# Expert-page pipeline: slot layout with buffer-reuse constraints, per-unit issue order on three engines, a third transposed-page buffer, and deeper rotation in the final normalisation

A Trainium2 kernel in raw Bass, reviewed for correctness before it was run.

## The reference

~~~python
import numpy as np
import jax
import jax.numpy as jnp
def _softmax(x, axis=-1):
    return jax.nn.softmax(x, axis=axis)
def _gelu(x):
    return jax.nn.gelu(x, approximate=True)
def _silu(x):
    return jax.nn.silu(x)
def _sigmoid(x):
    return jax.nn.sigmoid(x)
def _layernorm(x, axis=-1, eps=1e-05):
    m = jnp.mean(x, axis=axis, keepdims=True)
    v = jnp.var(x, axis=axis, keepdims=True)
    return (x - m) / jnp.sqrt(v + eps)
def _scatter_add(tgt, idx, src, axis=0):
    return tgt.at[idx].add(src)
def _segment_sum(src, seg, n):
    return jax.ops.segment_sum(src, seg, n)
kernel_name = 'mk_seq_postln_d1_jaxref_r8_0fd8a5'
def setup_inputs(seed: int=0):
    np.random.seed(seed)
    _w = jnp.asarray
    def _L0_attn_setup():
        import jax, jax.numpy as jnp
        import numpy as np
        D_MODEL = 128
        D_STATE = 16
        LN_EPS = 1e-05
        def _layernorm(x, w, b):
            mu = jnp.mean(x, axis=-1, keepdims=True)
            var = jnp.mean(jnp.square(x - mu), axis=-1, keepdims=True)
            return (x - mu) * jax.lax.rsqrt(var + LN_EPS) * w + b
        key = jax.random.key(seed)
        ks = jax.random.split(key, 12)
        B, S, D, N = (8, 512, D_MODEL, D_STATE)
        sD = 1.0 / np.sqrt(D)
        sN = 1.0 / np.sqrt(N)
        return {'x': jax.random.normal(ks[0], (B, S, D), dtype=jnp.float32), 'Ws': jax.random.uniform(ks[1], (N, D), jnp.float32, -sD, sD), 'bs': jax.random.uniform(ks[2], (N,), jnp.float32, -sD, sD), 'Wi': jax.random.uniform(ks[3], (N, D), jnp.float32, -sD, sD), 'bi': jax.random.uniform(ks[4], (N,), jnp.float32, -sD, sD), 'Wo': jax.random.uniform(ks[5], (D, N), jnp.float32, -sN, sN), 'bo': jax.random.uniform(ks[6], (D,), jnp.float32, -sN, sN), 'Wg': jax.random.uniform(ks[7], (D, D), jnp.float32, -sD, sD), 'bg': jax.random.uniform(ks[8], (D,), jnp.float32, -sD, sD), 'ln_w': jnp.ones((D,), jnp.float32), 'ln_b': jnp.zeros((D,), jnp.float32), 'A': jax.random.normal(ks[9], (N, N), dtype=jnp.float32) * 0.01}
    _L0_attn_in = _L0_attn_setup()
    def _L0_ffn_setup():
        import jax, jax.numpy as jnp
        import numpy as np
        from jax import lax
        D = 128
        H = 176
        E = 8
        K = 2
        ROUTER_SCALE = 1.0
        def _expert(x, w1, b1, w3, b3, w2, b2):
            h = jax.nn.silu((x @ w1 + b1) * (x @ w3 + b3))
            return h @ w2 + b2
        key = jax.random.key(seed)
        ks = jax.random.split(key, 16)
        s = 0.02
        inp = {'x': jax.random.normal(ks[0], (2, 256, D), dtype=jnp.float32), 'gate_w': jax.random.normal(ks[1], (E, D), dtype=jnp.float32) * s, 'gate_b': jax.random.normal(ks[2], (E,), dtype=jnp.float32) * s, 'w1': jax.random.normal(ks[3], (E, D, H), dtype=jnp.float32) * s, 'b1': jax.random.normal(ks[4], (E, H), dtype=jnp.float32) * s, 'w3': jax.random.normal(ks[5], (E, D, H), dtype=jnp.float32) * s, 'b3': jax.random.normal(ks[6], (E, H), dtype=jnp.float32) * s, 'w2': jax.random.normal(ks[7], (E, H, D), dtype=jnp.float32) * s, 'b2': jax.random.normal(ks[8], (E, D), dtype=jnp.float32) * s, 'sw1': jax.random.normal(ks[9], (D, H), dtype=jnp.float32) * s, 'sb1': jax.random.normal(ks[10], (H,), dtype=jnp.float32) * s, 'sw3': jax.random.normal(ks[11], (D, H), dtype=jnp.float32) * s, 'sb3': jax.random.normal(ks[12], (H,), dtype=jnp.float32) * s, 'sw2': jax.random.normal(ks[13], (H, D), dtype=jnp.float32) * s, 'sb2': jax.random.normal(ks[14], (D,), dtype=jnp.float32) * s}
        return inp
    _L0_ffn_in = _L0_ffn_setup()
    _d = {'L0_attn_x': _L0_attn_in['x'], 'L0_attn_Ws': _L0_attn_in['Ws'], 'L0_attn_bs': _L0_attn_in['bs'], 'L0_attn_Wi': _L0_attn_in['Wi'], 'L0_attn_bi': _L0_attn_in['bi'], 'L0_attn_Wo': _L0_attn_in['Wo'], 'L0_attn_bo': _L0_attn_in['bo'], 'L0_attn_Wg': _L0_attn_in['Wg'], 'L0_attn_bg': _L0_attn_in['bg'], 'L0_attn_ln_w': _L0_attn_in['ln_w'], 'L0_attn_ln_b': _L0_attn_in['ln_b'], 'L0_attn_A': _L0_attn_in['A'], 'L0_ffn_gate_w': _L0_ffn_in['gate_w'], 'L0_ffn_gate_b': _L0_ffn_in['gate_b'], 'L0_ffn_w1': _L0_ffn_in['w1'], 'L0_ffn_b1': _L0_ffn_in['b1'], 'L0_ffn_w3': _L0_ffn_in['w3'], 'L0_ffn_b3': _L0_ffn_in['b3'], 'L0_ffn_w2': _L0_ffn_in['w2'], 'L0_ffn_b2': _L0_ffn_in['b2'], 'L0_ffn_sw1': _L0_ffn_in['sw1'], 'L0_ffn_sb1': _L0_ffn_in['sb1'], 'L0_ffn_sw3': _L0_ffn_in['sw3'], 'L0_ffn_sb3': _L0_ffn_in['sb3'], 'L0_ffn_sw2': _L0_ffn_in['sw2'], 'L0_ffn_sb2': _L0_ffn_in['sb2']}
    _x0 = _d['L0_attn_x']
    _d['L0_attn_x'] = jax.random.normal(jax.random.fold_in(jax.random.key(seed), 1), (32, 256, 128), dtype=_x0.dtype)
    del _x0
    return _d
def reference(L0_attn_x, L0_attn_Ws, L0_attn_bs, L0_attn_Wi, L0_attn_bi, L0_attn_Wo, L0_attn_bo, L0_attn_Wg, L0_attn_bg, L0_attn_ln_w, L0_attn_ln_b, L0_attn_A, L0_ffn_gate_w, L0_ffn_gate_b, L0_ffn_w1, L0_ffn_b1, L0_ffn_w3, L0_ffn_b3, L0_ffn_w2, L0_ffn_b2, L0_ffn_sw1, L0_ffn_sb1, L0_ffn_sw3, L0_ffn_sb3, L0_ffn_sw2, L0_ffn_sb2):
    def _L0_attn_ref(x, Ws, bs, Wi, bi, Wo, bo, Wg, bg, ln_w, ln_b, A):
        import jax, jax.numpy as jnp
        import numpy as np
        D_MODEL = 128
        D_STATE = 16
        LN_EPS = 1e-05
        def _layernorm(x, w, b):
            mu = jnp.mean(x, axis=-1, keepdims=True)
            var = jnp.mean(jnp.square(x - mu), axis=-1, keepdims=True)
            return (x - mu) * jax.lax.rsqrt(var + LN_EPS) * w + b
        B, S, D = x.shape
        residual = x
        xn = _layernorm(x, ln_w, ln_b)
        u = jnp.einsum('bsd,nd->bsn', xn, Ws) + bs + jnp.einsum('bsd,nd->bsn', xn, Wi) + bi
        h0 = jnp.zeros((B, A.shape[0]), x.dtype)
        def step(h, u_t):
            h = jnp.tanh(h @ A.T + u_t)
            return (h, h)
        _, H = jax.lax.scan(step, h0, jnp.swapaxes(u, 0, 1))
        H = jnp.swapaxes(H, 0, 1)
        out = jnp.einsum('bsn,dn->bsd', H, Wo) + bo
        gate = jax.nn.sigmoid(jnp.einsum('bsd,ed->bse', xn, Wg) + bg)
        return out * gate + residual
    def _L0_ffn_ref(x, gate_w, gate_b, w1, b1, w3, b3, w2, b2, sw1, sb1, sw3, sb3, sw2, sb2):
        import jax, jax.numpy as jnp
        import numpy as np
        from jax import lax
        D = 128
        H = 176
        E = 8
        K = 2
        ROUTER_SCALE = 1.0
        def _expert(x, w1, b1, w3, b3, w2, b2):
            h = jax.nn.silu((x @ w1 + b1) * (x @ w3 + b3))
            return h @ w2 + b2
        shape = x.shape
        xf = x.reshape(-1, D)
        T = xf.shape[0]
        scores = jax.nn.softmax(xf @ gate_w.T, axis=-1)
        biased = scores + gate_b
        _, idx = lax.top_k(biased, K)
        w = jnp.take_along_axis(scores, idx, axis=-1) * ROUTER_SCALE
        rw = jnp.zeros((T, E), dtype=xf.dtype).at[jnp.arange(T)[:, None], idx].add(w)
        h = jax.nn.silu((jnp.einsum('td,edh->teh', xf, w1) + b1) * (jnp.einsum('td,edh->teh', xf, w3) + b3))
        oe = jnp.einsum('teh,ehd->ted', h, w2) + b2
        y = jnp.einsum('te,ted->td', rw, oe)
        z = _expert(xf, sw1, sb1, sw3, sb3, sw2, sb2)
        return (y + z).reshape(shape)
    x = L0_attn_x
    x = _layernorm(x + _L0_attn_ref(x, L0_attn_Ws, L0_attn_bs, L0_attn_Wi, L0_attn_bi, L0_attn_Wo, L0_attn_bo, L0_attn_Wg, L0_attn_bg, L0_attn_ln_w, L0_attn_ln_b, L0_attn_A), axis=-1)
    x = _layernorm(x + _L0_ffn_ref(x, L0_ffn_gate_w, L0_ffn_gate_b, L0_ffn_w1, L0_ffn_b1, L0_ffn_w3, L0_ffn_b3, L0_ffn_w2, L0_ffn_b2, L0_ffn_sw1, L0_ffn_sb1, L0_ffn_sw3, L0_ffn_sb3, L0_ffn_sw2, L0_ffn_sb2), axis=-1)
    return x
_drawn_inputs = setup_inputs
def setup_inputs(seed=0):
    import zlib
    import numpy as np
    out = dict(_drawn_inputs(seed))
    spreads = {'L0_attn_ln_w': (1.0, 0.6), 'L0_attn_ln_b': (0.0, 0.8)}
    factors = {'L0_attn_bs': 8.0,
     'L0_attn_bi': 8.0,
     'L0_attn_bg': 8.0,
     'L0_attn_A': 8.0,
     'L0_ffn_gate_w': 8.0,
     'L0_ffn_gate_b': 8.0,
     'L0_ffn_w1': 8.0,
     'L0_ffn_b1': 8.0,
     'L0_ffn_w3': 8.0,
     'L0_ffn_b3': 8.0,
     'L0_ffn_w2': 8.0,
     'L0_ffn_b2': 29.019,
     'L0_ffn_sw1': 8.0,
     'L0_ffn_sb1': 8.0,
     'L0_ffn_sw3': 8.0,
     'L0_ffn_sb3': 8.0,
     'L0_ffn_sw2': 8.0,
     'L0_ffn_sb2': 15.887}
    for name, (base, spread) in spreads.items():
        noise = np.random.default_rng([zlib.crc32(name.encode()), seed]).standard_normal(out[name].shape)
        drawn = base * np.exp(spread * noise) if base else spread * noise
        out[name] = jnp.asarray(drawn.astype(out[name].dtype))
    for name, factor in factors.items():
        out[name] = (out[name] * factor).astype(out[name].dtype)
    return out
~~~

## The kernel before

This version deadlocked:

~~~text
DeadlockException: Deadlock detected!
simulate(): machine quiescent with 14 timeline(s) still parked — deadlock:
  core 0 I-11666: parked on DeviceAcquire { device: Engine { engine: PE, component: WAIT_STAGE }, role: OTHER, parts: DeviceParts { mask: 65535, mode: 0 } }
  core 0 I-11666: parked on SemWait { wait: SyncWait { sync_type: semaphore, id: 196, ant_name: Some("zb_ready"), wait_mode: sem_ge_imm, wait_value: Some(71), wait_reg: None }, receive_overhead_ns: 29 }
  core 0 I-11668: parked on DeviceAcquire { device: Engine { engine: PE, component: WAIT_STAGE }, role: OTHER, parts: DeviceParts { mask: 65535, mode: 0 } }
  core 0 I-11672: parked on DeviceAcquire { device: Engine { engine: PE, component: WAIT_STAGE }, role: OTHER, parts: DeviceParts { mask: 65535, mode: 0 } }
  core 0 I-12804: parked on SemWait { wait: SyncWait { sync_type: semaphore, id: 198, ant_name: Some("down_ps"), wait_mode: sem_ge_imm, wait_value: Some(71), wait_reg: None }, receive_overhead_ns: 0 }
  core 0 I-3653: parked on SemWait { wait: SyncWait { sync_type: semaphore, id: 201, ant_name: Some("evacuated"), wait_mode: sem_ge_imm, wait_value: Some(70), wait_reg: None }, receive_overhead_ns: 8 }
  core 0 I-5841: parked on SemWait { wait: SyncWait { sync_type: semaphore, id: 200, ant_name: Some("wb_ps"), wait_mode: sem_ge_imm, wait_value: Some(72), wait_reg: None }, receive_overhead_ns: 8 }
[cut]
~~~

Parts that the change does not touch are left out, as marked.

~~~python
import concourse.bass as bass
from concourse import mybir
from contextlib import ExitStack
def rnn_gate_moe_block(nc, x, Ws, bs, Wi, bi, Wo, bo, Wg, bg, ln_w, ln_b, A,
                       gate_w, gate_b, w1, b1, w3, b3, w2, b2, sw1, sb1, sw3, sb3, sw2, sb2, out):
    fp32, bf16, int32 = mybir.dt.float32, mybir.dt.bfloat16, mybir.dt.int32
    ALU, ACT, AX = mybir.AluOpType, mybir.ActivationFunctionType, mybir.AxisListType
    B, S, D = x.shape
    N = A.shape[0]
    E, _, H = w1.shape
    P = 128
    STEPS = 16
    TOK = B * STEPS
    Q = TOK // P
    TILES = S // STEPS
    REST = H - P
    EPS = 1e-5
    FILLER, TAKEN = -2e30, -1e30
    ROUNDER = float(2 ** 23)
    CHUNKS = (8, 8)
    FIRST = [sum(CHUNKS[:c]) for c in range(len(CHUNKS))]
    LAST = [FIRST[c] + CHUNKS[c] - 1 for c in range(len(CHUNKS))]
    PAGE, HALF = 2 * P, 2
    PAGES = [(2 * TOK * t + E * (PAGE - 1)) // PAGE for t in CHUNKS]
    STRIDE = [TOK * t + PAGE for t in CHUNKS]
    ROW = D + 2
    DEST, GAIN = D, D + 1
    SLOTS_OUT = 2 * TOK * TILES
    W1A, W3A, WB, W2A, W2B, WIDE = 0, P, 2 * P, 3 * P, 4 * P, 5 * P
    BIAS = WB + REST
    REST3 = 64
    ONE, LARGE = 64, 64.0
    AT = dict(load=-48, in_stats=-38, in_rstd=-36, in_scale=-30, in_norm=-27, xnT=-19, xnT_out=-17, gate=-14, gate_out=-11, u=-5,
              ho=16, og=19, ogT=21, x1=23, mid_stats=24, mid_rstd=25, mid_norm=29, second=31, x1T=32, x1T_out=34,
              logits=40, logits_out=42, shared=37)
    ROUTE = dict(top=44, tanh=46, exp=48, score=50, best=52, take=54, rank=57, place=59, weigh=60, count=60, table=61, scatter=62)
    PAD_AT, PAGE_AT = 63, 74
    LOOK = 4
    NX, NW, NH, NY, NT, NE, NL, NG, NS = 10, 7, 3, 5, 5, 8, 5, 3, 6
    LATE, HELD_BACK = 10, 4
    STAGES = ("T", "xT", "w3a", "w1a", "wb", "t3a", "za", "t3b", "zb", "silu", "down", "down_too", "out", "send")
    SPARSE = dict(zip(STAGES, (0, 0, 1, 2, 3, 3, 4, 5, 6, 8, 10, 11, 13, 14)))
    MIXED = dict(zip(STAGES, (0, 1, 3, 3, 4, 4, 5, 5, 6, 7, 9, 9, 10, 11)))
    DENSE = dict(zip(STAGES, (0, 0, 1, 1, 1, 1, 1, 1, 1, 1, 3, 3, 3, 4)))
    def event(what, n, after=0):
        k, rest = divmod(n - AT[what] - after, STEPS)
        return k if rest == 0 and 0 <= k < TILES else None
    def pair(what, n):
        k, rest = divmod(n - ROUTE[what], STEPS)
        return k // 2 if rest == 0 and 0 <= k < TILES and k % 2 else None
    def chunk_of(k):
        return max(c for c in range(len(CHUNKS)) if FIRST[c] <= k)
    def closes(b):
        return 2 * b + 1 in LAST
    def lay_out_units():
        start = {}
        for k in range(TILES - HELD_BACK):
            for g in range(2):
                start[STEPS * k + AT["shared"] + 8 * g] = ("shared", k, g)
        j = 0
        for c in range(len(CHUNKS)):
            lo = STEPS * LAST[c] + PAGE_AT
            if c + 1 < len(CHUNKS):
                hi = STEPS * LAST[c + 1] + PAGE_AT
                chain = [n for n in range(lo, STEPS * TILES) if n not in start]
                after = [n for n in range(max(lo, STEPS * TILES), hi) if n not in start]
                early = PAGES[c] - LATE
                for i in range(early):
                    start[chain[i * len(chain) // early]] = ("page", j, c)
                    j += 1
                shared = [("shared", k, g) for k in range(TILES - HELD_BACK, TILES) for g in range(2)]
                units = len(shared) + LATE
                for i in range(units):
# ... lines 74 to 84 left out
    UNITS = lay_out_units()
    UNIT_AT = {unit[0]: u for u, unit in enumerate(UNITS)}
    SHARED_UNIT = {unit[2:4]: u for u, unit in enumerate(UNITS) if unit[1] == "shared"}
    UNIT_OF_PAGE = {unit[2]: u for u, unit in enumerate(UNITS) if unit[1] == "page"}
    BASE_PAGE = [sum(PAGES[:c]) for c in range(len(CHUNKS))]
    HELD = [(STEPS * k + AT["x1T"], STEPS * k + AT["x1T_out"] + 1) for k in range(TILES)]
    HELD += [(STEPS * k + ROUTE["rank"], STEPS * k + ROUTE["place"]) for k in range(1, TILES, 2)]
    HELD += [(STEPS * k + ROUTE["count"], STEPS * k + ROUTE["table"]) for k in LAST]
    def lay_out_stages():
        slots = []
        for n, kind, *rest in UNITS:
            pace = SPARSE if n < STEPS * LAST[0] + PAGE_AT - 1 else MIXED if n < STEPS * LAST[-1] + PAGE_AT else DENSE
            slot = {what: n + pace[what] for what in STAGES}
            if kind == "page":
                step = pace["xT"] - pace["T"]
                if slots:
                    slot["T"] = max(slot["T"], slots[-1]["xT"])
                while any(a < slot["T"] + step and slot["T"] < b or a == slot["T"] for a, b in HELD):
                    slot["T"] += 1
                slot["xT"] = max(slot["xT"], slot["T"] + step)
            if slots:
                old = slots[-1]
                if kind == "shared":
                    slot["T"] = slot["xT"] = old["xT"]
                slot["w3a"] = max(slot["w3a"], old["t3a"], slot["xT"] + (kind == "page"))
                slot["w3a"] = max(slot["w3a"], STEPS * rest[0] + AT["x1T_out"] + 1) if kind == "shared" else slot["w3a"]
                slot["w1a"] = max(slot["w1a"], old["za"], slot["w3a"])
                slot["wb"] = max(slot["wb"], old["zb"])
                slot["wb"] = max(slot["wb"], slot["w1a"])
                slot["t3a"] = max(slot["t3a"], slot["w3a"])
                slot["za"] = max(slot["za"], slot["t3a"], slot["w1a"])
                slot["t3b"] = max(slot["t3b"], slot["wb"], slot["t3a"])
                slot["zb"] = max(slot["zb"], slot["t3b"], slot["za"])
                slot["silu"] = max(slot["silu"], slot["zb"])
                slot["down"] = max(slot["down"], slot["silu"] + 1, old["out"])
                slot["down_too"] = max(slot["down_too"], slot["down"])
                slot["out"] = max(slot["out"], slot["down_too"])
                slot["send"] = max(slot["send"], slot["out"] + 1)
                for what in STAGES:
                    slot[what] = max(slot[what], old[what])
            slots.append(slot)
        return slots
    SLOT = lay_out_stages()
    def stage(what, n):
        return [u for u, slot in enumerate(SLOT) if slot[what] == n]
    def pages_at(what, n):
        return [(u, UNITS[u][2]) for u in stage(what, n) if UNITS[u][1] == "page"]
    def page_start(j):
        return UNITS[UNIT_OF_PAGE[j]][0]
    SUM_AT = {}
    for c in range(len(CHUNKS)):
        done = SLOT[UNIT_OF_PAGE[BASE_PAGE[c] + PAGES[c] - 1]]["send"] + 4
        for i in range(CHUNKS[c]):
            SUM_AT[FIRST[c] + i] = done + (4 * i if c + 1 < len(CHUNKS) else 2 * i)
    SUM_SLOT = {n: k for k, n in SUM_AT.items()}
    SUM_ORDER = sorted(SUM_AT, key=SUM_AT.get)
    TURN = {k: i for i, k in enumerate(SUM_ORDER)}
    def summed(n, after):
        return SUM_SLOT.get(n - after)
    BEGIN, END = -40, max(SUM_AT.values()) + 12
# ... lines 145 to 154 left out
    with ExitStack() as ctx:
        def sb(name, shape, dt=fp32):
            return ctx.enter_context(nc.sbuf_tensor(name, shape, dt))
        def pb(name, shape=(P, TOK)):
            return ctx.enter_context(nc.psum_tensor(name, list(shape), fp32))
        def sem(name):
            return ctx.enter_context(nc.semaphore(name))
        xs = [nc.dram_tensor(f"xs{c}", (E * STRIDE[c] + PAGE, ROW), fp32).ap() for c in range(len(CHUNKS))]
        ys = nc.dram_tensor("ys", (SLOTS_OUT + PAGE, D), fp32).ap()
        packed = nc.dram_tensor("packed", (E, P, WIDE), fp32).ap()
# ... lines 165 to 203 left out
        J = 2 * Q
# ... lines 205 to 218 left out
        prod, upto = sb("prod", [1, E, E]), sb("upto", [1, E])
        passed, jump = sb("passed", [1, max(PAGES), E]), sb("jump", [1, max(PAGES), E])
        expert_f, first_f = sb("expert_f", [1, max(PAGES)]), sb("first_f", [1, max(PAGES)])
        end_f = sb("end_f", [1, E])
        page_expert = [sb(f"page_expert{c}", [1, PAGES[c]], int32) for c in range(len(CHUNKS))]
        page_first = [sb(f"page_first{c}", [1, PAGES[c]], int32) for c in range(len(CHUNKS))]
        page_end = [sb(f"page_end{c}", [1, E], int32) for c in range(len(CHUNKS))]
        xp = [sb(f"xp{i}", [P, HALF, ROW]) for i in range(NX)]
        wp = [sb(f"wp{i}", [P, WIDE]) for i in range(NW)]
        xpT = [sb(f"xpT{i}", [D, PAGE]) for i in range(2)]
        t3a, t3b = [sb(f"t3a{i}", [P, PAGE]) for i in range(2)], [sb(f"t3b{i}", [REST, PAGE]) for i in range(2)]
        z, hid = [sb(f"z{i}", [P, 2 * PAGE]) for i in range(2)], [sb(f"hid{i}", [P, 2 * PAGE]) for i in range(NH)]
        yp = [sb(f"yp{i}", [P, HALF, D]) for i in range(NY)]
        yl = [weights[:, 0:E, :].rearrange("p e f -> p (e f)")[:, i * 2 * TOK:(i + 1) * 2 * TOK].rearrange(
            "p (q c d) -> p q c d", q=Q, c=2) for i in range(NL)]
        ysum = sb("ysum", [P, Q, D])
        yo, yn = xt[0:2], xt[2:5]
        pu = [pb(f"pu{i}") for i in range(2)]
        pm = pb("pm")
        pt, p1, p3, ph, py = pb("pt"), pb("p1"), pb("p3"), pb("ph"), pb("py")
        vectors_loaded, biases_loaded, rows_zeroed = sem("vectors_loaded"), sem("biases_loaded"), sem("rows_zeroed")
        state_weights_loaded, out_weights_loaded = sem("state_weights_loaded"), sem("out_weights_loaded")
        weights_zeroed, weights_loaded, gate_b_loaded = sem("weights_zeroed"), sem("weights_loaded"), sem("gate_b_loaded")
        biases_ready, packed_stored = sem("biases_ready"), sem("packed_stored")
        id_made, const_made, pool_step, consts_ready = sem("id_made"), sem("const_made"), sem("pool_step"), sem("consts_ready")
        setup_dve, setup_tr = sem("setup_dve"), sem("setup_tr")
# ... lines 245 to 268 left out
        block = ctx.enter_context(nc.Block())
        def wait(eng, s, v):
            if v > 0:
                eng.wait_ge(s, v)
# ... lines 273 to 278 left out
        PAIR_DONE = 16 * 4 * Q
        TABLE = 10
# ... lines 281 to 283 left out
        def _(sp):
            def one_row(v):
                return v.rearrange("(a d) -> a d", a=1)
            def load_x(k):
                if k >= NT:
                    sp.wait_ge(v_ready, k - NT + 1)
                sp.dma_start(xt[k % NT][:, :, :].rearrange("p q d -> p (q d)"), xv[k]).then_inc(x_loaded[k % NT], 16)
            load_x(0)
            for dst, src in ((ws_t, Ws), (wi_t, Wi), (a_t, A), (wg_t, Wg)):
# ... lines 293 to 298 left out
            for r, at, width, src, ssrc in ((0, 0, P, b1[:, 0:P], sb1[0:P]), (1, 0, P, b3[:, 0:P], sb3[0:P]),
                                            (2, 0, REST, b1[:, P:H], sb1[P:H]), (3, REST3, REST, b3[:, P:H], sb3[P:H])):
                sp.dma_start(brow[r * (E + 1):r * (E + 1) + E, at:at + width], src).then_inc(biases_loaded, 16)
                sp.dma_start(brow[r * (E + 1) + E:(r + 1) * (E + 1), at:at + width], one_row(ssrc)).then_inc(biases_loaded, 16)
            sp.dma_start(gb[:, :], gate_b.partition_broadcast(P)).then_inc(gate_b_loaded, 16)
            sp.wait_ge(weights_zeroed, 1)
            for at, width, wsrc, ssrc in ((W1A, P, w1[:, :, 0:P], sw1[:, 0:P]), (W3A, P, w3[:, :, 0:P], sw3[:, 0:P]),
# ... lines 306 to 308 left out
            for at, lo, hi in ((W2A, 0, P), (W2B, P, H)):
                sp.dma_start(weights[0:hi - lo, E, at:at + D], sw2[lo:hi, :]).then_inc(weights_loaded, 16)
                sp.dma_start(weights[0:hi - lo, 0:E, at:at + D], w2[:, lo:hi, :].rearrange("e h d -> h e d")).then_inc(weights_loaded, 16)
            sp.dma_start(weights[ONE:ONE + 1, 0:E, W2B:W2B + D], b2.rearrange("(a e) d -> a e d", a=1)).then_inc(weights_loaded, 16)
            sp.dma_start(weights[ONE:ONE + 1, E, W2B:W2B + D], one_row(sb2)).then_inc(weights_loaded, 16)
# ... lines 314 to 373 left out
        def _(g):
# ... lines 375 to 425 left out
            for n in range(BEGIN, END):
# ... lines 427 to 435 left out
                if k is not None:
                    if k >= NE:
                        g.wait_ge(xs_scattered[(k - NE) // 2], PAIR_DONE)
                    first = (k % NE) * 2 * Q
                    dest = x1[:, first:first + 2 * Q, DEST].bitcast(int32).rearrange("p (c q) -> p c q", c=2)
# ... lines 441 to 449 left out
        def _(act):
            act.wait_ge(rows_zeroed, 1)
            for r, src in enumerate((bg, ln_w, ln_b, bs, bi)):
                act.dma_start(vrow[r:r + 1, 0:src.shape[0]], src.rearrange("(a d) -> a d", a=1)).then_inc(vectors_loaded, 16)
            act.wait_ge(const_made, 1)
            nc.scalar.activation(primer[:, :], neghalf[:, :], ACT.Silu)
            def normalize(w, turn, src, dst, groups):
                act.wait_ge(shift_ready[w], turn + 1)
                for q in groups:
                    ins = nc.scalar.activation(dst[:, q, :], src[:, q, :], ACT.Identity, scale=rstd[w][turn % 2][:, q:q + 1],
                                               bias=shift[w][turn % 2][:, q:q + 1])
                if groups[-1] == Q - 1:
                    ins.then_inc(normed[w], 1)
            def bias_of(u, col, height, base=0):
                if UNITS[u][1] == "shared":
                    return weights[base:base + height, E, BIAS + col:BIAS + col + 1]
                return wp[UNITS[u][2] % NW][base:base + height, BIAS + col:BIAS + col + 1]
            def third_a(u):
                wait(act, za_ready, u - 1)
                act.wait_ge(w3_ps, u + 1)
                nc.scalar.activation(t3a[u % 2][:, :], p3[:, 0:PAGE], ACT.Identity, bias=bias_of(u, 1, P)).then_inc(t3a_ready, 1)
            def third_b(u):
                wait(act, zb_ready, u - 1)
                act.wait_ge(wb_ps, u + 1)
                nc.scalar.activation(t3b[u % 2][:, :], ph[REST3:REST3 + REST, 0:PAGE], ACT.Identity,
                                     bias=bias_of(u, 3, REST, REST3)).then_inc(t3b_ready, 1)
            def silu(u):
                wait(act, down_ps, u - NH + 1)
                act.wait_ge(za_ready, u + 1)
                act.wait_ge(zb_ready, u + 1)
                nc.scalar.activation(hid[u % NH][:, :], z[u % 2][:, :], ACT.Silu).then_inc(hid_ready, 1)
            for n in range(BEGIN, END):
                if n == AT["xnT_out"]:
                    act.wait_ge(state_weights_ready, 1)
                if 0 <= n < STEPS * TILES:
                    k, t = divmod(n, STEPS)
                    c = step_cols(t)
                    act.wait_ge(h_ps, n + 1)
                    nc.scalar.activation(hT[k % 2][0:N, c], pu[k % 2][0:N, c], ACT.Tanh, bias=bu[:, 0:1]).then_inc(h_ready, 1)
                for q in range(Q):
                    k = event("in_norm", n, q)
                    if k is not None:
                        wait(act, xnT_ps, k)
                        normalize("in", k, xt[k % NT], xn, (q,))
                for h in range(2):
                    cols = slice(h * PAGE, (h + 1) * PAGE)
                    k = event("xnT_out", n, h)
                    if k is not None:
                        act.wait_ge(xnT_ps, k + 1)
                        ins = nc.scalar.activation(xnT[k % 2][:, cols], pm[:, cols], ACT.Identity, scale=lnw, bias=lnb)
                        if h:
                            ins.then_inc(xnT_ready, 1)
                    k = event("gate_out", n, h)
                    if k is not None:
                        act.wait_ge(gate_ps, k + 1)
                        wait(act, og_ready, k - NG + 1)
                        ins = nc.scalar.activation(gth[k % NG][:, cols], pm[:, cols], ACT.Tanh, scale=0.5, bias=bgh[:, 0:1])
                        if h:
                            ins.then_inc(gate_ready, 1)
                    k = event("x1T_out", n, h)
                    if k is not None:
                        act.wait_ge(x1T_ps, k + 1)
                        if k >= NS:
                            act.wait_ge(lg_ps, k - NS + 1)
                            act.wait_ge(wb_ps, SHARED_UNIT[k - NS, 1] + 1)
                        ins = nc.scalar.activation(x1T[k % NS][:, cols], pt[:, cols], ACT.Identity)
                        if h:
                            ins.then_inc(x1T_ready, 1)
                b = pair("tanh", n)
                if b is not None:
                    act.wait_ge(route_step, 22 * b + 2)
                    nc.scalar.activation(ex8["th"][:, :, :], ex8["ls"][:, :, :], ACT.Tanh, scale=0.125).then_inc(th_ready, 1)
                for u, j in pages_at("xT", n):
                    act.wait_ge(xpT_ps, j + 1)
                    if j >= 2:
                        act.wait_ge(wb_ps, UNIT_OF_PAGE[j - 2] + 1)
                    nc.scalar.activation(xpT[j % 2][:, :], pt[:, 0:PAGE], ACT.Identity).then_inc(xpT_ready, 1)
                for u in stage("t3a", n):
                    third_a(u)
                for u in stage("t3b", n):
                    third_b(u)
                for u in stage("silu", n):
                    silu(u)
                for q in range(Q):
                    k = summed(n, 4 + q)
                    if k is not None:
                        i = TURN[k]
                        if q == 0:
                            wait(act, out_stored[i % 3], 16 * (i // 3))
                        normalize("out", i, yo[i % 2], yn[i % 3], (q,))
                k = summed(n, 8)
                if k is not None:
                    i = TURN[k]
                    act.wait_ge(normed["out"], i + 1)
                    act.dma_start(ov[k], yn[i % 3][:, :, :].rearrange("p q d -> p (q d)")).then_inc(out_stored[i % 3], 16)
        @block.vector
        def _(v):
            count_of = [0]
            def link(ins):
                count_of[0] += 1
# ... lines 550 to 589 left out
            def expert_biases():
# ... lines 591 to 594 left out
                nc.vector.tensor_copy(weights[:, :, BIAS:BIAS + 4],
                                      ph[:, 0:4 * (E + 1)].rearrange("p (r e) -> p e r", r=4)).then_inc(biases_ready, 1)
            def moments(w, src, turn):
                for q in range(Q):
                    ins = nc.vector.bn_stats(out=stats[w][turn % 2][:, q, :], in_=src[:, q, :])
# ... lines 600 to 604 left out
            def scale(w, turn):
                v.wait_ge(pool_r[w], 2 * turn + 2)
                wait(v, normed[w], turn - 1)
                nc.vector.scalar_tensor_tensor(out=shift[w][turn % 2][:, :], in0=mv[w][turn % 2][:, :, 0], scalar=-1.0,
                                               in1=rstd[w][turn % 2][:, :], op0=ALU.mult, op1=ALU.mult).then_inc(shift_ready[w], 1)
            def across(t):
                return t.unsqueeze(2).to_broadcast([P, J, E])
            def chained(b, step):
                if step:
                    v.wait_ge(route_step, 22 * b + step)
            def route_top(b):
                v.wait_ge(lg_ready, 2 * b + 2)
                nc.vector.tensor_reduce(out=row["max"][:, :], in_=lg[b % 2][:, :, :], op=ALU.max, axis=AX.X).then_inc(route_step, 1)
                chained(b, 1)
                tt(out=ex8["ls"][:, :, :], in0=lg[b % 2][:, :, :], in1=across(row["max"][:, :]), op=ALU.subtract).then_inc(route_step, 1)
            def route_exp(b):
                v.wait_ge(th_ready, b + 1)
                nc.vector.tensor_scalar(out=ex8["den"][:, :, :], in0=ex8["th"][:, :, :], scalar1=-1.0, scalar2=1.0,
                                        op0=ALU.mult, op1=ALU.add).then_inc(route_step, 1)
                chained(b, 3)
                nc.vector.reciprocal(ex8["rec"][:, :, :], ex8["den"][:, :, :]).then_inc(route_step, 1)
# ... lines 626 to 700 left out
            def table(c):
# ... lines 702 to 730 left out
                then(9)
                tt(out=first_f[:, 0:n], in0=first_f[:, 0:n], in1=at_f[:, 0:n], op=ALU.add).then_inc(table_step, 1)
                then(10)
                nc.vector.tensor_scalar(out=page_first[c][:, :], in0=first_f[:, 0:n], scalar1=float(E * STRIDE[c]), scalar2=None,
                                        op0=ALU.min).then_inc(table_ready, 1)
            def packed_of(u):
                return weights[:, E, :] if UNITS[u][1] == "shared" else wp[UNITS[u][2] % NW][:, :]
            def gate_a(u):
                wait(v, hid_ready, u - 1)
                v.wait_ge(t3a_ready, u + 1)
                v.wait_ge(w1_ps, u + 1)
                nc.vector.scalar_tensor_tensor(out=z[u % 2][:, 0:PAGE], in0=p1[:, 0:PAGE], scalar=packed_of(u)[:, BIAS:BIAS + 1],
                                               in1=t3a[u % 2][:, :], op0=ALU.add, op1=ALU.mult).then_inc(za_ready, 1)
            def gate_b(u):
                v.wait_ge(t3b_ready, u + 1)
                nc.vector.scalar_tensor_tensor(out=z[u % 2][0:REST, PAGE:2 * PAGE], in0=ph[0:REST, 0:PAGE],
                                               scalar=packed_of(u)[0:REST, BIAS + 2:BIAS + 3],
                                               in1=t3b[u % 2][:, :], op0=ALU.add, op1=ALU.mult).then_inc(zb_ready, 1)
            def result(u):
                v.wait_ge(down_ps, u + 1)
                y = py[:, 0:PAGE].rearrange("p (h d) -> p h d", h=HALF)
                if UNITS[u][1] == "shared":
                    k, half = UNITS[u][2:4]
                    v.wait_ge(normed["mid"], k + 1)
                    qs = slice(half * HALF, (half + 1) * HALF)
                    tt(out=yb[k][:, qs, :], in0=y, in1=x1_rows(k, 0)[:, qs, :], op=ALU.add).then_inc(evacuated, 1)
                else:
                    j = UNITS[u][2]
                    if j >= NY:
                        v.wait_ge(y_scattered[j % NY], page_done(j - NY))
                    tt(out=yp[j % NY][:, :, :], in0=y, in1=xp[j % NX][:, :, GAIN].unsqueeze(2).to_broadcast([P, HALF, D]),
                       op=ALU.mult).then_inc(evacuated, 1)
            for n in range(BEGIN, END):
# ... lines 764 to 766 left out
                if k is not None:
                    v.wait_ge(x_loaded[k % NT], 16 * (k // NT + 1))
                    moments("in", xt[k % NT], k)
                k = event("in_scale", n)
# ... lines 771 to 777 left out
                if k is not None:
                    v.wait_ge(ho_ps, k + 1)
                    v.wait_ge(gate_ready, k + 1)
                    nc.vector.scalar_tensor_tensor(out=og[:, :], in0=gth[k % NG][:, :], scalar=1.0, in1=pu[k % 2][:, :],
                                                   op0=ALU.add, op1=ALU.mult).then_inc(og_ready, 1)
                k = event("x1", n)
                if k is not None:
                    v.wait_ge(ogT_ps, k + 1)
                    wait(v, normed["mid"], k - 1)
                    nc.vector.scalar_tensor_tensor(out=x1r[k % 2][:, :, :], in0=xt[k % NT][:, :, :], scalar=4.0,
                                                   in1=pu[k % 2][:, :].rearrange("p (q d) -> p q d", q=Q),
                                                   op0=ALU.mult, op1=ALU.add).then_inc(v_ready, 1)
                k = event("mid_stats", n)
                if k is not None:
# ... lines 792 to 794 left out
                if k is not None:
                    if k >= NE:
                        v.wait_ge(xs_scattered[(k - NE) // 2], PAIR_DONE)
                        v.wait_ge(second_copied, 16 * (k - NE + 1))
                    v.wait_ge(pool_r["mid"], 2 * k + 2)
                    for q in range(Q):
                        ins = nc.vector.tensor_scalar(out=x1_rows(k, 0)[:, q, :], in0=x1r[k % 2][:, q, :], scalar1=mv["mid"][k % 2][:, q, 0:1],
                                                      scalar2=rstd["mid"][k % 2][:, q:q + 1], op0=ALU.subtract, op1=ALU.mult)
                    ins.then_inc(normed["mid"], 1)
                k = event("logits_out", n)
                if k is not None:
# ... lines 806 to 809 left out
                                   ("take", route_take), ("place", route_place), ("weigh", route_weigh)):
                    b = pair(what, n)
                    if b is not None:
                        part(b)
                b = pair("table", n)
                if b is not None and closes(b):
                    table(chunk_of(2 * b))
                for u in stage("out", n):
                    result(u)
                for u in stage("za", n):
                    gate_a(u)
                for u in stage("zb", n):
                    gate_b(u)
                k = summed(n, 0)
                if k is not None:
                    i = TURN[k]
                    v.wait_ge(yl_loaded[i % NL], 16 * (i // NL + 1))
                    tt(out=ysum[:, :, :], in0=yl[i % NL][:, :, 0, :], in1=yl[i % NL][:, :, 1, :], op=ALU.add).then_inc(ysum_ready, 1)
                k = summed(n, 1)
                if k is not None:
                    i = TURN[k]
                    v.wait_ge(ysum_ready, i + 1)
                    wait(v, normed["out"], i - 1)
                    tt(out=yo[i % 2][:, :, :], in0=ysum[:, :, :], in1=yb[k][:, :, :], op=ALU.add).then_inc(yo_ready, 1)
                k = summed(n, 2)
                if k is not None:
                    v.wait_ge(yo_ready, TURN[k] + 1)
                    moments("out", yo[TURN[k] % 2], TURN[k])
                k = summed(n, 3)
                if k is not None:
                    scale("out", TURN[k])
        @block.tensor
        def _(pe):
            pe.wait_ge(id_made, 1)
            pe.wait_ge(setup_dve, 3)
            t = p1
            nc.tensor.transpose(t[:, 0:N], wsi_t[:, :], ident[0:N, 0:N])
# ... lines 847 to 872 left out
                                     start=False, stop=False, skip_group_check=True)
                for s in range(1, J):
                    ins = nc.tensor.matmul(pt[:, s * E:w], ones[:, :], flat[:, 0:w - s * E], start=False, stop=(s == J - 1),
                                           skip_group_check=True)
                ins.then_inc(rank_ps, 1)
            def unit_of(u):
                kind, a, g = UNITS[u][1:4]
                if kind == "shared":
                    return weights[:, E, :], x1T[a % NS][:, g * PAGE:(g + 1) * PAGE]
                return wp[a % NW][:, :], xpT[a % 2][:, :]
            def up_w3(u):
                kind, a = UNITS[u][1:3]
                w, src = unit_of(u)
                if u == 0:
                    pe.wait_ge(biases_ready, 1)
                if kind == "shared":
                    pe.wait_ge(x1T_ready, a + 1)
                else:
                    pe.wait_ge(wp_loaded[a % NW], 16 * (a // NW + 1))
                    pe.wait_ge(xpT_ready, a + 1)
                wait(pe, t3a_ready, u)
                nc.tensor.matmul(p3[:, 0:PAGE], w[:, W3A:W3A + P], src, start=True, stop=True).then_inc(w3_ps, 1)
            def up_w1(u):
                w, src = unit_of(u)
                wait(pe, za_ready, u)
                nc.tensor.matmul(p1[:, 0:PAGE], w[:, W1A:W1A + P], src, start=True, stop=True).then_inc(w1_ps, 1)
            def up_rest(u):
                w, src = unit_of(u)
                wait(pe, zb_ready, u)
                nc.tensor.matmul(ph[:, 0:PAGE], w[:, WB:WB + P], src, start=True, stop=True).then_inc(wb_ps, 1)
            def down(u, h):
                w = unit_of(u)[0]
                wait(pe, evacuated, u)
                pe.wait_ge(hid_ready, u + 1)
                o = py[:, h * D:(h + 1) * D]
                nc.tensor.matmul(o, hid[u % NH][:, h * P:(h + 1) * P], w[:, W2A:W2A + D], start=True, stop=False)
                ins = nc.tensor.matmul(o, hid[u % NH][:, PAGE + h * P:PAGE + (h + 1) * P], w[:, W2B:W2B + D], start=False, stop=True)
                if h == HALF - 1:
                    ins.then_inc(down_ps, 1)
            def first_after(what, then, k):
                return sum(STEPS * i + AT[what] < STEPS * k + AT[then] for i in range(TILES))
            def transposer_free(n):
                wait(pe, x1T_ready, sum(STEPS * k + AT["x1T"] < n for k in range(TILES)))
                wait(pe, place_ready, sum(STEPS * (2 * b + 1) + ROUTE["rank"] < n for b in range(TILES // 2)))
                counts = sum(STEPS * k + ROUTE["count"] < n for k in LAST)
                wait(pe, table_step, TABLE * (counts - 1) + 1)
                wait(pe, xpT_ready, sum(slot["T"] < n for slot, unit in zip(SLOT, UNITS) if unit[1] == "page"))
            for n in range(BEGIN, END):
                if n == -2:
                    other_weights()
                if 0 <= n < STEPS * TILES:
                    k, t = divmod(n, STEPS)
                    before = hT[k % 2 if t else 1 - k % 2][:, step_cols((t - 1) % STEPS)]
                    wait(pe, h_ready, n)
                    nc.tensor.matmul(pu[k % 2][:, step_cols(t)], aT[:, :], before, start=False, stop=True,
                                     skip_group_check=True).then_inc(h_ps, 1)
                for u in sorted({*stage("down", n), *stage("down_too", n)}):
                    if SLOT[u]["down"] == n:
                        down(u, 0)
                    if SLOT[u]["down_too"] == n:
                        down(u, 1)
                k = event("xnT", n)
                if k is not None:
                    pe.wait_ge(normed["in"], k + 1)
                    wait(pe, lg_ready, first_after("logits", "xnT", k))
                    four_transposes(pm, lambda q: xn[:, q, :], xnT_ps)
                k = event("gate", n)
# ... lines 940 to 948 left out
                if k is not None:
                    wait(pe, v_ready, k - 1)
                    nc.tensor.matmul(pu[k % 2][:, 0:PAGE], wsiT[:, :], xnT[k % 2][:, 0:PAGE], start=True, stop=True, skip_group_check=True)
                k = event("u", n, 1)
# ... lines 953 to 968 left out
                if k is not None:
                    pe.wait_ge(normed["mid"], k + 1)
                    transposer_free(n)
                    four_transposes(pt, lambda q: x1_rows(k, 0)[:, q, :], x1T_ps)
                k = event("logits", n)
                if k is not None:
                    pe.wait_ge(x1T_ready, k + 1)
                    pe.wait_ge(gate_ready, first_after("gate", "logits", k))
                    wait(pe, lg_ready, k)
                    for q in range(Q):
                        ins = nc.tensor.matmul(pm[:, q * E:(q + 1) * E], x1T[k % NS][:, q * P:(q + 1) * P], gwT[:, :],
# ... lines 980 to 988 left out
                    nc.tensor.matmul(pt[:, J * E:J * E + E], ones[:, :], held[b % 2][:, :], start=True, stop=True,
                                     skip_group_check=True).then_inc(count_ps, 1)
                for u, j in pages_at("T", n):
                    pe.wait_ge(xp_loaded[j % NX], 16 * (j // NX + 1))
                    transposer_free(n)
                    wait(pe, xpT_ready, j)
                    for h in range(HALF):
                        ins = nc.tensor.transpose(pt[:, h * P:(h + 1) * P], xp[j % NX][:, h, 0:D], ident[:, :])
                    ins.then_inc(xpT_ps, 1)
                for u in stage("w3a", n):
                    up_w3(u)
                for u in stage("w1a", n):
                    up_w1(u)
                for u in stage("wb", n):
                    up_rest(u)
_INS = ["x", "Ws", "bs", "Wi", "bi", "Wo", "bo", "Wg", "bg", "ln_w", "ln_b", "A"]
_FFN = ["gate_w", "gate_b", "w1", "b1", "w3", "b3", "w2", "b2", "sw1", "sb1", "sw3", "sb3", "sw2", "sb2"]
def kernel(**inputs):
    import numpy as _np
    import concourse.bacc as _bacc
    from concourse import mybir as _mybir
    from concourse.bass_utils import run_bass_kernel_spmd as _run
    nc = _bacc.Bacc("TRN2", target_bir_lowering=False, num_devices=1)
    arrays, args = {}, []
    for name in [f"L0_attn_{n}" for n in _INS] + [f"L0_ffn_{n}" for n in _FFN]:
        a = _np.ascontiguousarray(inputs[name])
        arrays[f"in_{name}"] = a
        args.append(nc.dram_tensor(f"in_{name}", a.shape, _mybir.dt.from_np(a.dtype), kind="ExternalInput").ap())
    shape = arrays["in_L0_attn_x"].shape
    args.append(nc.dram_tensor("out", shape, _mybir.dt.float32, kind="ExternalOutput").ap())
# ... lines 1019 to 1022 left out
~~~

## The change

The change makes the static schedule of the shared and expert-page units respect the buffer reuse that the semaphores enforce. Slots for the page transpose, `za` and `silu` now follow the stages that free their buffers, and PE, ACT and DVE issue each step's stages unit by unit instead of stage by stage. A third `xpT` buffer and a later start for the first chunk's pages (`PAGE_AT` 90) give the pipeline room. The last normalisation rotates three `yo` and three `yn` buffers, taking `xn` as the third `yn`, so that sums two steps apart can overlap.

~~~diff
--- before.py
+++ after.py
@@ -33,11 +33,11 @@
     AT = dict(load=-48, in_stats=-38, in_rstd=-36, in_scale=-30, in_norm=-27, xnT=-19, xnT_out=-17, gate=-14, gate_out=-11, u=-5,
               ho=16, og=19, ogT=21, x1=23, mid_stats=24, mid_rstd=25, mid_norm=29, second=31, x1T=32, x1T_out=34,
               logits=40, logits_out=42, shared=37)
     ROUTE = dict(top=44, tanh=46, exp=48, score=50, best=52, take=54, rank=57, place=59, weigh=60, count=60, table=61, scatter=62)
-    PAD_AT, PAGE_AT = 63, 74
+    PAD_AT, PAGE_AT = 63, (90, 74)
     LOOK = 4
-    NX, NW, NH, NY, NT, NE, NL, NG, NS = 10, 7, 3, 5, 5, 8, 5, 3, 6
+    NX, NW, NH, NY, NT, NE, NL, NG, NS, NP = 10, 7, 3, 5, 5, 8, 5, 3, 6, 3
     LATE, HELD_BACK = 10, 4
     STAGES = ("T", "xT", "w3a", "w1a", "wb", "t3a", "za", "t3b", "zb", "silu", "down", "down_too", "out", "send")
     SPARSE = dict(zip(STAGES, (0, 0, 1, 2, 3, 3, 4, 5, 6, 8, 10, 11, 13, 14)))
     MIXED = dict(zip(STAGES, (0, 1, 3, 3, 4, 4, 5, 5, 6, 7, 9, 9, 10, 11)))
@@ -58,11 +58,11 @@
             for g in range(2):
                 start[STEPS * k + AT["shared"] + 8 * g] = ("shared", k, g)
         j = 0
         for c in range(len(CHUNKS)):
-            lo = STEPS * LAST[c] + PAGE_AT
+            lo = STEPS * LAST[c] + PAGE_AT[c]
             if c + 1 < len(CHUNKS):
-                hi = STEPS * LAST[c + 1] + PAGE_AT
+                hi = STEPS * LAST[c + 1] + PAGE_AT[c + 1]
                 chain = [n for n in range(lo, STEPS * TILES) if n not in start]
                 after = [n for n in range(max(lo, STEPS * TILES), hi) if n not in start]
                 early = PAGES[c] - LATE
                 for i in range(early):
@@ -90,16 +90,18 @@
     HELD = [(STEPS * k + AT["x1T"], STEPS * k + AT["x1T_out"] + 1) for k in range(TILES)]
     HELD += [(STEPS * k + ROUTE["rank"], STEPS * k + ROUTE["place"]) for k in range(1, TILES, 2)]
     HELD += [(STEPS * k + ROUTE["count"], STEPS * k + ROUTE["table"]) for k in LAST]
     def lay_out_stages():
-        slots = []
+        slots, pages = [], []
         for n, kind, *rest in UNITS:
-            pace = SPARSE if n < STEPS * LAST[0] + PAGE_AT - 1 else MIXED if n < STEPS * LAST[-1] + PAGE_AT else DENSE
+            pace = SPARSE if n < STEPS * LAST[0] + PAGE_AT[0] - 1 else MIXED if n < STEPS * LAST[-1] + PAGE_AT[-1] else DENSE
             slot = {what: n + pace[what] for what in STAGES}
             if kind == "page":
                 step = pace["xT"] - pace["T"]
                 if slots:
                     slot["T"] = max(slot["T"], slots[-1]["xT"])
+                if rest[0] >= NP:
+                    slot["T"] = max(slot["T"], pages[-NP]["wb"] + 1 - step)
                 while any(a < slot["T"] + step and slot["T"] < b or a == slot["T"] for a, b in HELD):
                     slot["T"] += 1
                 slot["xT"] = max(slot["xT"], slot["T"] + step)
             if slots:
@@ -111,23 +113,27 @@
                 slot["w1a"] = max(slot["w1a"], old["za"], slot["w3a"])
                 slot["wb"] = max(slot["wb"], old["zb"])
                 slot["wb"] = max(slot["wb"], slot["w1a"])
                 slot["t3a"] = max(slot["t3a"], slot["w3a"])
-                slot["za"] = max(slot["za"], slot["t3a"], slot["w1a"])
+                slot["za"] = max(slot["za"], slot["t3a"], slot["w1a"], slots[-2]["silu"] if len(slots) > 1 else 0)
                 slot["t3b"] = max(slot["t3b"], slot["wb"], slot["t3a"])
                 slot["zb"] = max(slot["zb"], slot["t3b"], slot["za"])
-                slot["silu"] = max(slot["silu"], slot["zb"])
+                slot["silu"] = max(slot["silu"], slot["zb"], slots[-NH]["down_too"] if len(slots) >= NH else 0)
                 slot["down"] = max(slot["down"], slot["silu"] + 1, old["out"])
                 slot["down_too"] = max(slot["down_too"], slot["down"])
                 slot["out"] = max(slot["out"], slot["down_too"])
                 slot["send"] = max(slot["send"], slot["out"] + 1)
                 for what in STAGES:
                     slot[what] = max(slot[what], old[what])
             slots.append(slot)
+            if kind == "page":
+                pages.append(slot)
         return slots
     SLOT = lay_out_stages()
     def stage(what, n):
         return [u for u, slot in enumerate(SLOT) if slot[what] == n]
+    def units_at(n, *whats):
+        return [u for u, slot in enumerate(SLOT) if any(slot[what] == n for what in whats)]
     def pages_at(what, n):
         return [(u, UNITS[u][2]) for u in stage(what, n) if UNITS[u][1] == "page"]
     def page_start(j):
         return UNITS[UNIT_OF_PAGE[j]][0]
@@ -224,16 +230,16 @@
         page_first = [sb(f"page_first{c}", [1, PAGES[c]], int32) for c in range(len(CHUNKS))]
         page_end = [sb(f"page_end{c}", [1, E], int32) for c in range(len(CHUNKS))]
         xp = [sb(f"xp{i}", [P, HALF, ROW]) for i in range(NX)]
         wp = [sb(f"wp{i}", [P, WIDE]) for i in range(NW)]
-        xpT = [sb(f"xpT{i}", [D, PAGE]) for i in range(2)]
+        xpT = [sb(f"xpT{i}", [D, PAGE]) for i in range(NP)]
         t3a, t3b = [sb(f"t3a{i}", [P, PAGE]) for i in range(2)], [sb(f"t3b{i}", [REST, PAGE]) for i in range(2)]
         z, hid = [sb(f"z{i}", [P, 2 * PAGE]) for i in range(2)], [sb(f"hid{i}", [P, 2 * PAGE]) for i in range(NH)]
         yp = [sb(f"yp{i}", [P, HALF, D]) for i in range(NY)]
         yl = [weights[:, 0:E, :].rearrange("p e f -> p (e f)")[:, i * 2 * TOK:(i + 1) * 2 * TOK].rearrange(
             "p (q c d) -> p q c d", q=Q, c=2) for i in range(NL)]
         ysum = sb("ysum", [P, Q, D])
-        yo, yn = xt[0:2], xt[2:5]
+        yo, yn = xt[0:3], [*xt[3:5], xn]
         pu = [pb(f"pu{i}") for i in range(2)]
         pm = pb("pm")
         pt, p1, p3, ph, py = pb("pt"), pb("p1"), pb("p3"), pb("ph"), pb("py")
         vectors_loaded, biases_loaded, rows_zeroed = sem("vectors_loaded"), sem("biases_loaded"), sem("rows_zeroed")
@@ -520,25 +526,26 @@
                     act.wait_ge(route_step, 22 * b + 2)
                     nc.scalar.activation(ex8["th"][:, :, :], ex8["ls"][:, :, :], ACT.Tanh, scale=0.125).then_inc(th_ready, 1)
                 for u, j in pages_at("xT", n):
                     act.wait_ge(xpT_ps, j + 1)
-                    if j >= 2:
-                        act.wait_ge(wb_ps, UNIT_OF_PAGE[j - 2] + 1)
-                    nc.scalar.activation(xpT[j % 2][:, :], pt[:, 0:PAGE], ACT.Identity).then_inc(xpT_ready, 1)
-                for u in stage("t3a", n):
-                    third_a(u)
-                for u in stage("t3b", n):
-                    third_b(u)
-                for u in stage("silu", n):
-                    silu(u)
+                    if j >= NP:
+                        act.wait_ge(wb_ps, UNIT_OF_PAGE[j - NP] + 1)
+                    nc.scalar.activation(xpT[j % NP][:, :], pt[:, 0:PAGE], ACT.Identity).then_inc(xpT_ready, 1)
+                for u in units_at(n, "t3a", "t3b", "silu"):
+                    if SLOT[u]["t3a"] == n:
+                        third_a(u)
+                    if SLOT[u]["t3b"] == n:
+                        third_b(u)
+                    if SLOT[u]["silu"] == n:
+                        silu(u)
                 for q in range(Q):
                     k = summed(n, 4 + q)
                     if k is not None:
                         i = TURN[k]
                         if q == 0:
                             wait(act, out_stored[i % 3], 16 * (i // 3))
-                        normalize("out", i, yo[i % 2], yn[i % 3], (q,))
-                k = summed(n, 8)
+                        normalize("out", i, yo[i % 3], yn[i % 3], (q,))
+                k = summed(n, 7)
                 if k is not None:
                     i = TURN[k]
                     act.wait_ge(normed["out"], i + 1)
                     act.dma_start(ov[k], yn[i % 3][:, :, :].rearrange("p q d -> p (q d)")).then_inc(out_stored[i % 3], 16)
@@ -815,27 +822,29 @@
                 if b is not None and closes(b):
                     table(chunk_of(2 * b))
                 for u in stage("out", n):
                     result(u)
-                for u in stage("za", n):
-                    gate_a(u)
-                for u in stage("zb", n):
-                    gate_b(u)
+                for u in units_at(n, "za", "zb"):
+                    if SLOT[u]["za"] == n:
+                        gate_a(u)
+                    if SLOT[u]["zb"] == n:
+                        gate_b(u)
                 k = summed(n, 0)
                 if k is not None:
                     i = TURN[k]
                     v.wait_ge(yl_loaded[i % NL], 16 * (i // NL + 1))
+                    wait(v, yo_ready, i)
                     tt(out=ysum[:, :, :], in0=yl[i % NL][:, :, 0, :], in1=yl[i % NL][:, :, 1, :], op=ALU.add).then_inc(ysum_ready, 1)
                 k = summed(n, 1)
                 if k is not None:
                     i = TURN[k]
                     v.wait_ge(ysum_ready, i + 1)
-                    wait(v, normed["out"], i - 1)
-                    tt(out=yo[i % 2][:, :, :], in0=ysum[:, :, :], in1=yb[k][:, :, :], op=ALU.add).then_inc(yo_ready, 1)
+                    wait(v, normed["out"], i - 2)
+                    tt(out=yo[i % 3][:, :, :], in0=ysum[:, :, :], in1=yb[k][:, :, :], op=ALU.add).then_inc(yo_ready, 1)
                 k = summed(n, 2)
                 if k is not None:
                     v.wait_ge(yo_ready, TURN[k] + 1)
-                    moments("out", yo[TURN[k] % 2], TURN[k])
+                    moments("out", yo[TURN[k] % 3], TURN[k])
                 k = summed(n, 3)
                 if k is not None:
                     scale("out", TURN[k])
         @block.tensor
@@ -878,9 +887,9 @@
             def unit_of(u):
                 kind, a, g = UNITS[u][1:4]
                 if kind == "shared":
                     return weights[:, E, :], x1T[a % NS][:, g * PAGE:(g + 1) * PAGE]
-                return wp[a % NW][:, :], xpT[a % 2][:, :]
+                return wp[a % NW][:, :], xpT[a % NP][:, :]
             def up_w3(u):
                 kind, a = UNITS[u][1:3]
                 w, src = unit_of(u)
                 if u == 0:
@@ -925,9 +934,9 @@
                     before = hT[k % 2 if t else 1 - k % 2][:, step_cols((t - 1) % STEPS)]
                     wait(pe, h_ready, n)
                     nc.tensor.matmul(pu[k % 2][:, step_cols(t)], aT[:, :], before, start=False, stop=True,
                                      skip_group_check=True).then_inc(h_ps, 1)
-                for u in sorted({*stage("down", n), *stage("down_too", n)}):
+                for u in units_at(n, "down", "down_too"):
                     if SLOT[u]["down"] == n:
                         down(u, 0)
                     if SLOT[u]["down_too"] == n:
                         down(u, 1)
@@ -994,14 +1003,15 @@
                     wait(pe, xpT_ready, j)
                     for h in range(HALF):
                         ins = nc.tensor.transpose(pt[:, h * P:(h + 1) * P], xp[j % NX][:, h, 0:D], ident[:, :])
                     ins.then_inc(xpT_ps, 1)
-                for u in stage("w3a", n):
-                    up_w3(u)
-                for u in stage("w1a", n):
-                    up_w1(u)
-                for u in stage("wb", n):
-                    up_rest(u)
+                for u in units_at(n, "w3a", "w1a", "wb"):
+                    if SLOT[u]["w3a"] == n:
+                        up_w3(u)
+                    if SLOT[u]["w1a"] == n:
+                        up_w1(u)
+                    if SLOT[u]["wb"] == n:
+                        up_rest(u)
 _INS = ["x", "Ws", "bs", "Wi", "bi", "Wo", "bo", "Wg", "bg", "ln_w", "ln_b", "A"]
 _FFN = ["gate_w", "gate_b", "w1", "b1", "w3", "b3", "w2", "b2", "sw1", "sb1", "sw3", "sb3", "sw2", "sb2"]
 def kernel(**inputs):
     import numpy as _np
~~~

## The check

The check is the build for the chip, then a run in the instruction-level simulator with its race detector on. The run must end, and the outputs must be finite and agree with the reference within bounds. The ways it can end:

A. it passes
B. a data race: two accesses to the same memory (SBUF, PSUM or DRAM) that nothing orders, a PSUM bank conflict among them
C. a semaphore race: a wait that different increments can meet, or an increment or clear that is not ordered with a wait and can change what the wait sees
D. deadlock or hang: instructions wait on each other for ever, whether the build finds the cycle, the simulator stops, or the run times out
E. NaN or inf turns up in an output or on the way
F. wrong values: finite, but they differ from the reference by more than the check allows
G. a read of memory that was never written or still holds another tile's data, or an access out of bounds
H. the build refuses the kernel: no space, an operand or instruction that the hardware rules do not allow, or a check of the builder such as low-precision accumulation
I. the chip stops the program with an error

## The review, before the run

The main risk is a cycle between in-order engines. A safe order exists if every wait points to an earlier (step, unit, stage). Within a step, downs and results come first, then T and `xT`, then the per-unit stages.

**Waits against slots**
- `up_w3`, `up_w1` and `up_rest` wait for unit u-1's `t3a`, `za` and `zb`. The layout has `old["t3a"]`, `old["za"]` and `old["zb"]`. Equal steps are safe because `units_at` goes by unit.
- `gate_a` waits `hid_ready` u-1, covered by `slots[-2]["silu"]`. `silu` waits `down_ps` u-2, covered by `slots[-NH]["down_too"]`. PE issues downs before ups, so equality is safe.
- `xT` waits `wb_ps` of page j-3, and T ≥ `pages[-NP]["wb"] + 1 - step` puts that wb strictly earlier.
- `down(u)` waits result(u-1). The layout has `old["out"]`, and DVE runs `out` before `za`/`zb`.
- `third_a` waits `za_ready` u-1, that is `za(u-2)`, and no slot rule states it. This is the place of least trust.

**Numbers for that place**
- TILES is 16 and each chunk has 39 pages.
- First chunk: the page at 202 is pushed to T=203 by the rank window and gets t3a 206, za 207. Next page: t3a 207, za 208. Shared unit at 205: t3a 209 ≥ 207. Page at 206: t3a 210 ≥ 208.
- After the x1T windows at 208, 224 and 240 the backlog keeps t3a at or after za(u-2).
- Mixed to dense, taking unit 70 at 310 and one page per step from 314 (that layout is hidden): unit 70 has za 315, zb 316, silu 317, down 319, out 320.
- Unit 71: t3a 315, za 315, wb 316, silu 317, down 320. Unit 72: t3a 316, za 317. Unit 73: t3a 317, silu 319. Unit 74: t3a 318, silu 320, down 321. From unit 75, down is n+3 again.
- t3a(u) ≥ za(u-2) holds throughout. At step 317 ACT runs silu 70, 71, 72, then t3a 73; DVE runs za/zb 72, then 73. No cycle.

**Loads and scatters (bodies hidden)**
- A `wp` reload plausibly waits for the down of page j-7. Page 46 has T 321 and down(71) is 320; page 49 has T 324 and down(74) is 321.
- Result of page 43 at 321 waits for page 38's scatter, sent at 321. Nothing visible blocks that send. A page load in the sending engine's own queue could.

**Data ordering**
- `xpT[j % 3]`: `wb` is its last reader and is waited for. `t3a`, `z`, `hid` and the eight PSUM banks keep their guards.
- `yo[i % 3]`: `wait(v, normed["out"], i - 2)` means turn i-3, its previous user, is done.
- `yn[i % 3]`: `out_stored[i % 3]` ≥ 16*(i//3) covers the store of i-3.
- `xn` as a `yn`: its last PE reader is covered by ACT's `act.wait_ge(xnT_ps, k + 1)` at k=15.
- `xt[2]` as a `yo`: DVE is ordered after ACT's last read through `normed["in"]` in `scale`.
- `ysum` reuse is guarded by `wait(v, yo_ready, i)`.
- `shift` is guarded by `wait(v, normed[w], turn - 1)`.
- `rstd["out"]` stays double-buffered, and the weaker `yo` wait no longer covers turn i-2. The rstd writer's code is hidden. For "in" at k=2 nothing visible orders that write either, so a shared helper must already wait on `normed`.
- The store at `summed(n, 7)` follows q=3 in the same step and waits for `normed`.

**Final sums:** at spacing 2, yo(i) waits for turn i-3, which finishes on ACT at S_i+1 without needing anything later from DVE. No cycle.

**Space and numerics:** the extra `xpT` costs 1 KiB per partition. My partial count is near 190 to 200 KiB against about 208 usable per the Trainium skill's "SBUF — State Buffer" page, so it is tight. The arithmetic is unchanged.

Chances: A 63%, B 9%, C 2%, D 15%, E 1%, F 4%, G 2%, H 4%, I 0%.

Forecast: A

## The result

The version passed the check. It also gave the right result on a Trainium2 chip.

## Why

**What the earlier run decides.** TILES is 16 and `PAGES` works out at 39 for each chunk, so 32 shared units and 39 first-chunk pages fill units 0 to 70. If `UNITS` is sorted by start, unit 71 is the first page of the second chunk and the first unit at DENSE pace. The stop sits on that boundary. PE is parked on `zb_ready` ≥ 71, which is `up_rest(71)` asking for `gate_b(70)`. Another instruction is parked on `wb_ps` ≥ 72, which asks for `up_rest(71)` itself. `evacuated` ≥ 70 is unmet too, so DVE had not finished `result(69)`.

**The cycle that fits.** DVE's own parked line is cut and the start steps are left out, so this part is inferred. Take unit 70 at 310 and one page per step from 314.
- The old layout gives `gate_b(70)` step 316 and also gives `gate_a(72)` step 316.
- The old DVE loop issued all `za` of a step before any `zb`, so `gate_a(72)` stood ahead of `gate_b(70)`.
- `gate_a(72)` runs `wait(v, hid_ready, u - 1)`, which needs `silu(70)`.
- `silu(70)`, at 317 on ACT, runs `act.wait_ge(zb_ready, u + 1)`, which needs `gate_b(70)`, standing behind the waiter on DVE.
- ACT would have stopped even before `silu(70)`, at a wait for `up_rest(71)`: either `third_b(71)` or the `xT` of the page two later. That matches the `wb_ps` line.

**What orders it now.** The `za` rule includes `slots[-2]["silu"]`. While unit 72 is laid out, that entry is unit 70, so `gate_a(72)` moves to 317, after `gate_b(70)`. `units_at` then issues each step unit by unit. With the same start steps the `za` rule alone is not enough. At 317 the old ACT order would put `third_b(73)` ahead of `silu(70)`. `third_b(73)` needs `up_rest(73)`, which needs `gate_b(72)`. On DVE `gate_b(72)` stands after `gate_a(72)`, which needs `silu(70)`. Keeping the old stage-by-stage order would probably stop again (not run).

**The other reuse rules.** `slots[-NH]["down_too"]` matches `wait(act, down_ps, u - NH + 1)`: both name unit u-3. PE issues its downs before its ups within a step, so an equal step is safe. `pages[-NP]["wb"] + 1 - step` puts `xT` after the `wb` that last reads `xpT[j % NP]`, and `act.wait_ge(wb_ps, UNIT_OF_PAGE[j - NP] + 1)` enforces it. Leaving `a % 2` in `unit_of` while ACT wrote `j % NP` would have fed matmuls another page (not run).

**The final sums.** `wait(v, normed["out"], i - 2)` means turn i-3 is normalised, and turn i-3 is the previous user of `yo[i % 3]`. The write, `moments` and `normalize` all use the same modulus. `yn[i % 3]` is held by `wait(act, out_stored[i % 3], 16 * (i // 3))`. `xn` may serve as a `yn` because ACT has already passed `act.wait_ge(xnT_ps, k + 1)` for the last tile. `wait(v, yo_ready, i)` keeps `ysum` from being overwritten before the previous add has read it.

**Not settled.** Which of the layout rule, the unit order, the third `xpT` and the later `PAGE_AT` was strictly necessary is not shown, since no run leaves one out. The engine that waited for `down_ps` ≥ 71 is not named in the report. Any guard on `rstd["out"]` is in omitted lines; the run shows only that the race detector found nothing there.

## On a chip

The chip run agreed, so for that run nothing remains open. In general a simulator pass does not show what state earlier kernels leave behind: the Trainium skill's "PSUM — Partial Sum Buffer" page says the has_written bits persist across kernels, and the recurrence matmul with `start=False` depends on the `start=True` projection having put them in a known state. This rests on that page and on those two code lines.

## The review in hindsight

The forecast was right. The deciding step was to compare semaphore waits with slot rules, including equal steps: "Equal steps are safe because `units_at` goes by unit", followed by the worked mixed-to-dense handover.

There is one real gap. The review never used the deadlock report that came with the old version. Counting units would have shown that `zb_ready` ≥ 71 and `wb_ps` ≥ 72 fall exactly on the unit 70/71 boundary. The old `za`-before-`zb` loop then gives a candidate cycle that `slots[-2]["silu"]` cuts. Without that, the review showed that the new order looks acyclic but not that the change meets the earlier failure, and 15% stayed on a deadlock.

"t3a(u) ≥ za(u-2) holds throughout" was also stated from sampled units and assumed start steps; no slot rule enforces it.

## What to carry to other kernels

When a static schedule places work on in-order engines, give every semaphore wait a matching layout rule, and check that work sharing a step is issued so the producer never stands behind a waiter that needs it. Look hardest at the point where the pace changes, because a faster unit can be laid ahead of a slower one's unfinished stages. Turn the semaphore values of an earlier deadlock into unit numbers and find those units in each engine's order before judging the fix. When a buffer's rotation grows, change the modulus in every reader and writer and the count in the wait together.
